# A change to a kernel

A Trainium2 kernel in raw Bass. Each change is traced through the code before it is run; then its result is given, and at the end why.

## The inputs

From the reference program:

~~~python
kernel_name = 'mk_xattn_seq_d1_seqx_r4_994c63'
~~~

The reference program's inputs, by name, type and shape:

~~~text
x: float32 [4, 1024, 256]
ctx_1024: float32 [4, 154, 256]
L0_xattn_W_qkv: float32 [256, 768]
L0_xattn_W_self_out: float32 [256, 256]
L0_xattn_W_q: float32 [256, 256]
L0_xattn_W_kv: float32 [256, 512]
L0_xattn_W_cross_out: float32 [256, 256]
L0_xattn_W1: float32 [256, 1024]
L0_xattn_b1: float32 [1024]
L0_xattn_W2: float32 [1024, 256]
L0_xattn_b2: float32 [256]
L0_xattn_ln1_scale: float32 [256]
L0_xattn_ln1_bias: float32 [256]
L0_xattn_ln2_scale: float32 [256]
L0_xattn_ln2_bias: float32 [256]
L0_xattn_ln3_scale: float32 [256]
L0_xattn_ln3_bias: float32 [256]
~~~

## The kernel

This version passes the check below. Parts that the changes do not touch are left out, as marked.

~~~python
from contextlib import ExitStack
import concourse.bass as bass
from concourse import mybir
ALU = mybir.AluOpType
ACT = mybir.ActivationFunctionType
AX = mybir.AxisListType
F32 = mybir.dt.float32
BF16 = mybir.dt.bfloat16
F32R = mybir.dt.float32r
P = 128
EPS = 1e-6
MASKED = -1e30
# ... lines 13 to 16 left out
):
    B, L, D = x.shape
    LX = ctx_in.shape[1]
    F = w1.shape[1]
    H, DK = 16, 16
    SCALE = float(DK) ** -0.5
    KC = D // P
    FC = F // P
    HF = 512
    TT = HF // P
    NV = DK + 1
    KPX = LX // 2
    NPART = 3
# ... lines 30 to 34 left out
    MROWS = P - NPART
    ONES_BF2 = 1.0019378662109375
    def dram(name, shape, dt):
        return nc.dram_tensor(name, shape, dt, kind="Internal").ap()
# ... lines 39 to 52 left out
    with ExitStack() as ctx:
        def sb(name, shape, dt=F32):
            return ctx.enter_context(nc.sbuf_tensor(name, shape, dt))
        def sem(name):
            return ctx.enter_context(nc.semaphore(name))
        bank = ctx.enter_context(nc.psum_tensor("bank", [P, 8, HF], F32))
        wqkv_sb = sb("wqkv_sb", [P, KC, 3 * D])
        wso_sb = sb("wso_sb", [P, KC, D])
# ... lines 61 to 66 stand in the diff
        b2_sb = sb("b2_sb", [P, D])
        lns_sb = sb("lns_sb", [P, 3, KC])
        lnb_sb = sb("lnb_sb", [P, 3, KC])
        ident = sb("ident", [P, P])
        ident_bf = sb("ident_bf", [P, P], BF16)
        causal_bf = sb("causal_bf", [P, P], BF16)
# ... lines 73 to 76 left out
        xt = sb("xt", [P, 2, TT, D])
# ... lines 78 to 83 left out
        nxT = sb("nxT", [P, 2, KC, HF])
# ... lines 85 to 91 left out
        mx = sb("mx", [P, 2, 2, 32])
        mxc = sb("mxc", [P, 2, 32])
        nm = sb("nm", [32, 2, NPART, P], BF16)
        nmf = sb("nmf", [32, P])
# ... lines 96 to 100 left out
        with ExitStack() as room:
            def sb_room(name, shape, dt=F32):
                return room.enter_context(nc.sbuf_tensor(name, shape, dt))
            NPT = 16
            probs = sb_room("probs", [P, NPT, HF])
            parts = probs[:, 0:6, :].rearrange("p a t -> p (a t)").bitcast(BF16).rearrange("p (s c t) -> p s c t", s=4, c=NPART)
# ... lines 107 to 117 stand in the diff
        hT_hi, hT_lo = sb("hT_hi", [P, FC, HF], F32R), sb("hT_lo", [P, FC, HF], F32R)
        w1_hi, w1_lo = sb("w1_hi", [P, KC, F], F32R), sb("w1_lo", [P, KC, F], F32R)
        w2_hi, w2_lo = sb("w2_hi", [P, FC, D], F32R), sb("w2_lo", [P, FC, D], F32R)
# ... lines 121 to 132 stand in the diff
        class Dense:
            def __init__(self, n, sums, stored):
                self.x_in = [sem(f"{n}_x_in{i}") for i in range(2)]
# ... lines 136 to 141 left out
                self.rstd_ready = sem(f"{n}_rstd_ready")
# ... lines 143 to 152 left out
        A, C, E = Dense("A", False, 4), Dense("C", True, 2), Dense("E", True, 0)
        x1_stored = [sem(f"x1_stored{i}") for i in range(2)]
        v_ready, v_evac = sem("v_ready"), sem("v_evac")
        v_stored = [sem(f"v_stored{i}") for i in range(2)]
        cx_in, ctp_ready, cxT_ready = sem("cx_in"), sem("ctp_ready"), sem("cxT_ready")
# ... lines 158 to 167 left out
        class Attention:
# ... lines 169 to 221 left out
            def tile_use(self, v, n):
                if isinstance(v, int) and v == 0:
                    return n
                return (self.MT + 1) * v + n - (n < self.M0)
            def turn_use(self, v):
# ... lines 227 to 232 stand in the diff
        def order_heads(copy, dst, src, c, done):
            for k in range(KC):
                (copy)(
                    dst[:, k, P * c:P * c + P].rearrange("p (g d i) -> p g d i", g=2, d=DK),
                    src[:, k, P * c:P * c + P].rearrange("p (i g d) -> p g d i", g=2, d=DK)).then_inc(done, 1)
        def keys_of(a, w):
            return k_st[w][:, :, :].rearrange("p i t -> p (i t)")[:, 0:4 * a.nk].rearrange("p (i t) -> p i t", i=4)
        def fill_stacks(eng, w, filled):
            for st, value in ((q_st[w], 0.0), (k_st[w], ONES_BF2)):
                eng.memset(st[KROWS:P, :, :].rearrange("p i t -> p (i t)").bitcast(F32), value).then_inc(filled, 1)
# ... lines 243 to 253 left out
        def _(sp):
# ... lines 255 to 267 left out
            def store_a(b, more):
                if more:
                    for hf in range(2):
                        sp.wait_ge(A.nx_ready, 2 * b + hf + 1)
                        load_x(A, x, b + 1, hf)
                for hf in range(2):
                    for s in range(4):
                        dst = (q_parts, k_parts)[s // 2]
                        sp.wait_ge(A.parts_ready, 10 * b + 4 * hf + s + 1)
                        sp.dma_start(one(dst, 2 * b + s % 2).rearrange("u s p t -> p (u s) t")[:, :, HF * hf:HF * hf + HF],
                                     parts[:, s]).then_inc(A.parts_stored[s], 16)
                    sp.wait_ge(v_evac, 2 + 5 * b + 2 * hf + 2)
                    sp.dma_start(tokens(v_aug, b, hf),
                                 vst[:, hf].rearrange("p t h e -> p t (h e)")).then_inc(v_stored[hf], 16)
                if more:
                    sp.wait_ge(ctp_ready, b + 1)
                    load_ctx(b + 1)
                for c in range(2):
                    sp.wait_ge(A.parts_ready, 10 * b + 8 + c + 1)
                    sp.dma_start(one(kx_parts, 2 * b + c).rearrange("u s p t -> p (u s) t"),
                                 partsx[:, c]).then_inc(px_stored[c], 16)
# ... lines 289 to 295 stand in the diff
                for side, st, src, n in (("q", q_st, a.q_dram, L), ("k", k_st, a.k_dram, a.nk)):
                    for r, first, count in RUNS[side] if side in sides else ():
                        rows = one(src, u).rearrange("u s (g d i) t -> (u s) g d (i t)", g=2, d=DK)[:, w % 2]
                        rows = rows[first:first + count] if side == "k" else rows[first:first + 1].to_broadcast([count, DK, 4 * n])
                        sp.dma_start(st[w][DK * r:DK * (r + count), :, :].rearrange("p i t -> p (i t)")[:, 0:4 * n],
                                     rows).then_inc(a.stack_in[w], 16)
# ... lines 302 to 304 left out
                             one(a.v_dram, v0 // 4 + b).rearrange("b (k p) (c e) -> p (b k) c e", p=a.kp, c=2)[:, :, c]
                             ).then_inc(a.v_in[c], 16)
            for s in range(4):
# ... lines 308 to 313 stand in the diff
            for s in range(2):
                sp.wait_ge(v_stored[s], 16 + 16 * B)
                sp.wait_ge(px_stored[s], 16 + 16 * B)
            sp.wait_ge(vx_stored, 16 + 16 * B)
            def attention(a, then):
                def rows(v0, b):
                    v, par = v0 + 4 * b, v0 % 2
                    sp.wait_ge(a.nm_ready, v + 1)
                    sp.dma_start(max_rows[par].rearrange("s r t -> r s t"), nm[:, par]).then_inc(a.rows_out[par], 16)
                    sp.wait_ge(a.rows_out[par], 16 * (v0 // 2 + 2 * b + 1))
# ... lines 324 to 430 left out
        def _(pe):
            def transposes(ph, n, hf, b0):
                pe.wait_ge(ph.nx_ready, n + 1)
                for k in range(KC):
                    for t in range(TT):
                        last = pe.transpose(bank[:, b0 + k, P * t:P * t + P], nx[:, hf, t, P * k:P * k + P], ident[:, :])
                    last.then_inc(ph.tp_ready, 1)
            def project(dst, w, cols, src):
# ... lines 439 to 515 stand in the diff
                    m = a.s_banks[(4 * (a.NS * v0 + s) + i) % a.SB]
                    if s == 0 and i == 0:
                        pe.wait_ge(a.rows_in[v0 % 2], 16 * (v0 // 2 + 2 * b + 1))
                    pe.wait_ge(a.exp_done, 4 * (a.NS * v + s) + i + 1)
                    pe.matmul(bank[0:a.kp, m, 0:n], keys_of(a, w)[:, i, a.kp * kb:a.kp * kb + a.kp],
                              q_st[w][:, i, lo:lo + n], start=True, stop=True).then_inc(a.st_ready, 1)
                def weigh(v0, b, s):
                    v, w = v0 + 4 * b, v0 % 4
                    hf, kb, lo, n = a.steps[s]
# ... lines 525 to 532 left out
                    for i in range(4):
                        pt = (4 * (a.NS * v0 + s) + i) % NPT
                        col = 8 * NV * kb + NV * (2 * i + w % 2)
                        last = pe.matmul(bank[32 * i:32 * i + 32, a.acc[hf % a.AB], lo - HF * hf:lo - HF * hf + n],
                                         v_cur[w // 2][0:a.kp, col:col + 32],
                                         probs[0:a.kp, pt, 0:n], start=(kb == 0), stop=(s == a.last[hf]))
                    last.then_inc(a.pv_done, 1)
                def slot(q, b):
                    v0, s = q // a.NS, q % a.NS
                    some = list(a.beside[s]) if v0 + 2 < 4 * B else []
                    for i in range(4):
# ... lines 544 to 564 stand in the diff
                pe.wait_ge(ph.x_in[hf], 32 * b + 32)
                for i in range(2):
                    pe.wait_ge(ph.xn_done, 2 + 2 * n + i - 1)
                    for t in range(2 * i, 2 * i + 2):
                        for k in range(KC):
                            last = pe.matmul(bank[:, i, D * (t % 2):D * (t % 2) + D], cT[:, hf, k, P * t:P * t + P], w[:, k, :],
                                             start=(k == 0), stop=(k == KC - 1))
                    last.then_inc(ph.o_ready, 1)
            def dense_c(b, more):
                for hf in range(2):
                    n = 2 * b + hf
                    transposes(C, n, hf, 2)
                    if more:
                        out_project(C, wso_sb, b + 1, hf)
                    pe.wait_ge(C.nxT_ready, 2 * n + 2)
                    for c in range(2):
                        pe.wait_ge(C.rest_ready, 2 + 2 * n + c - 1)
# ... lines 582 to 589 stand in the diff
                dense_c(b, True)
# ... lines 591 to 602 stand in the diff
                for i in range(2):
                    pe.wait_ge(E.xn_done, 2 + 2 * n + i - 1)
                    for t in range(2 * i, 2 * i + 2):
                        last = product(bank[:, i, D * (t % 2):D * (t % 2) + D],
                                       [(cT_hi[:, hf, k, P * t:P * t + P], cT_lo[:, hf, k, P * t:P * t + P], wco_hi[:, k, :],
                                         wco_lo[:, k, :]) for k in range(KC)])
                    last.then_inc(E.o_ready, 1)
            def dense_e(b, more):
                for hf in range(2):
# ... lines 612 to 623 left out
                    for i in range(2):
                        pe.wait_ge(y_done, 2 + 2 * n + i - 1)
                        for t in range(2 * i, 2 * i + 2):
                            last = product(bank[:, 6 + i, D * (t % 2):D * (t % 2) + D],
# ... lines 628 to 637 left out
            with pe.Fori(0, B - 1) as b:
# ... lines 639 to 641 left out
        def _(act):
            act.dma_start(wqkv_sb[:, :, :], w_qkv.rearrange("(k p) n -> p k n", p=P)).then_inc(w_in, 16)
            act.dma_start(wkv_sb[:, :, :], w_kv.rearrange("(k p) n -> p k n", p=P)).then_inc(w_in, 16)
            with nc.allow_non_contiguous_dma(reason="vectors of 256 and 1024 elements"):
                for i, (s, z) in enumerate(((ln1_s, ln1_b), (ln2_s, ln2_b), (ln3_s, ln3_b))):
                    act.dma_start(lns_sb[:, i, :], s.rearrange("(k p) -> p k", p=P)).then_inc(w_in, 16)
# ... lines 648 to 654 stand in the diff
            act.sem_inc(SA.exp_done, SA.SB)
            act.sem_inc(XA.exp_done, XA.SB)
            def scaled(ph, i, n, hf, b0):
                for k in range(KC):
                    act.wait_ge(ph.tp_ready, 2 * n + k + 1)
                    act.activation(nxT[:, hf, k, :], bank[:, b0 + k, :], ACT.Identity, bias=lnb_sb[:, i, k:k + 1],
                                   scale=lns_sb[:, i, k:k + 1]).then_inc(ph.nxT_ready, 1)
            act.wait_ge(w_in, 16 * 9)
            act.wait_ge(ones_ok, 6)
            def high(ph, use, dst, src):
                act.wait_ge(ph.p_ready, use + 1)
                act.copy(dst, src).then_inc(ph.hi_ready, 1)
            def middle(ph, prime, use, dst, src):
                act.wait_ge(ph.rest_ready, prime + use + 1)
                act.copy(dst, src).then_inc(ph.mid_done, 1)
            def values_a(b, hf, i):
                act.wait_ge(v_ready, 5 * b + 2 * hf + i + 1)
                for t in range(2 * i, 2 * i + 2):
# ... lines 673 to 695 stand in the diff
                for c in range(2):
                    middle(A, 10, 10 * b + 8 + c, partsx[:, c, 1, :], restx[:, c])
                act.wait_ge(vx_stored, 16 * b + 16)
                act.wait_ge(v_ready, 5 * b + 5)
                for kb in range(2):
# ... lines 701 to 711 stand in the diff
                    if v0 >= 4 * B:
                        return
                    v = v0 + 4 * b
                    n = a.steps[s][3]
                    step = a.NS * v + s
                    act.wait_ge(a.pv_done, step + 1)
                    for i in range(4):
                        act.wait_ge(a.st_ready, 4 * step + i + 1)
                        use = 4 * (a.NS * v0 + s) + i
                        act.activation(probs[0:a.kp, use % NPT, 0:n], bank[0:a.kp, a.s_banks[use % a.SB], 0:n], ACT.Exp,
# ... lines 722 to 759 left out
        def _(dve):
# ... lines 761 to 774 left out
            def moments(ph, src, n, hf):
                for t in range(TT):
                    last = dve.bn_stats(stats[:, hf, t, :], src[:, hf, t, :])
# ... lines 778 to 780 left out
                for t in range(TT):
                    last = dve.bn_aggr(mv[:, hf, t, :], stats[:, hf, t, :])
                last.then_inc(ph.var_ready, 1)
            def normalize(ph, src, n, hf):
                dve.wait_ge(ph.rstd_ready, n + 1)
                for t in range(TT):
                    last = dve.tensor_scalar(nx[:, hf, t, :], src[:, hf, t, :], mv[:, hf, t, 0:1], rstd[:, hf, t:t + 1],
                                             ALU.subtract, ALU.mult)
                last.then_inc(ph.nx_ready, 1)
# ... lines 790 to 831 stand in the diff
                    dve.wait_ge(a.pv_done, PROBS_STEPS + a.NS * v + a.last[hf] + 1)
                    dve.transpose(oT[:, hf].rearrange("p c d -> p (c d)"), bank[:, a.acc[hf % a.AB], :]).then_inc(a.acc_free, 1)
                def invert(v0, b, hf):
                    n = 2 * (v0 + 4 * b) + hf
                    dve.wait_ge(a.acc_free, 2 + n + 1)
                    dve.reciprocal(rs[:, hf, :], oT[:, hf, :, DK]).then_inc(a.rs_done, 1)
# ... lines 838 to 842 left out
                def slot(q, b):
                    v0, s = q // a.NS, q % a.NS
# ... lines 845 to 856 stand in the diff
                            turn_sums(v1, b, hf)
                        v1, s1 = divmod(q - TAIL, a.NS)
# ... lines 859 to 874 stand in the diff
                dve.wait_ge(w_high, n)
                dve.tensor_tensor(lo[:, :, :], w[:, :, :], hi[:, :, :].bitcast(F32), ALU.subtract).then_inc(w_low, 1)
            attention(SA)
            def residual(ph, b, hf, per=16):
                n = 2 * b + hf
                dve.wait_ge(ph.x_in[hf], per * b + per)
                for i in range(2):
                    dve.wait_ge(ph.o_ready, 2 * n + i + 1)
                    dve.tensor_tensor(xn[:, hf, 2 * i:2 * i + 2, :], xt[:, hf, 2 * i:2 * i + 2, :],
                                      bank[:, i, :].rearrange("p (t d) -> p t d", t=2), ALU.add).then_inc(ph.xn_done, 1)
# ... lines 885 to 948 left out
        def _(pool):
# ... lines 950 to 963 left out
            def deviation(ph, n, hf):
                pool.wait_ge(ph.var_ready, n + 1)
                pool.tensor_tensor(veps[:, hf, :], mv[:, hf, :, 1], eps_sb[:, :], ALU.add).then_inc(ph.eps_done, 1)
                pool.wait_ge(ph.eps_done, n + 1)
                pool.tensor_tensor(rstd[:, hf, :], veps[:, hf, :], minus_half[:, :], ALU.pow).then_inc(ph.rstd_ready, 1)
            def lowest(ph, use, src, mid, low):
                pool.wait_ge(ph.mid_done, use + 1)
                pool.tensor_tensor(low, src, mid, ALU.subtract).then_inc(ph.parts_ready, 1)
            def dense_a(b, more):
                for hf in range(2):
                    for s in range(4):
                        lowest(A, 10 * b + 4 * hf + s, rest[:, s], parts[:, s, 1, :], parts[:, s, 2, :])
                        if s == 1 and more:
# ... lines 977 to 997 stand in the diff
                def mask(v0, b, s):
                    for p in range(2):
                        use = 4 * (a.NS * v0 + s) + 2 * p
                        pool.wait_ge(a.exp_done, a.SB + use + 2 + 4 * b * 4 * a.NS)
                        pool.sem_inc(a.exp_seen, 1)
                        tri = probs[:, use % NPT:use % NPT + 2, 0:P]
                        pool.affine_select(out=tri, in_=tri, compare_op=ALU.is_ge, fill=0.0, base=0,
                                           pattern=[[0, 2], [1, P]], channel_multiplier=-1).then_inc(a.mask_done, 1)
                def negated_parts(v0, b):
                    v, par = v0 + 4 * b, v0 % 2
# ... lines 1008 to 1037 left out
            def dense_c(b, more):
                for hf in range(2):
                    n = 2 * b + hf
                    if more:
                        deviation(C, n + 2, hf)
                    for c in range(2):
                        lowest(C, 2 * n + c, rest[:, c], parts[:, c, 1, :], parts[:, c, 2, :])
            for hf in range(2):
                deviation(C, hf, hf)
            with pool.Fori(0, B - 1) as b:
# ... lines 1048 to 1054 stand in the diff
                pool.tensor_tensor(xt[:, hf], xn[:, hf], b2_sb[:, :].unsqueeze(1).to_broadcast([P, TT, D]),
                                   ALU.add).then_inc(xb_ready, 1)
            def dense_e(b, more):
                for hf in range(2):
                    n = 2 * b + hf
                    for f in range(FC):
                        pool.wait_ge(h_hi, FC * n + f + 1)
                        pool.tensor_tensor(hT_lo[:, f, :], hT[:, f % HRING, :], hT_hi[:, f, :].bitcast(F32), ALU.subtract).then_inc(h_lo, 1)
                    if hf == 0 or more:
# ... lines 1064 to 1084 left out
    shape = arrays["in_x_dram"].shape
# ... lines 1086 to 1089 left out
~~~

## The check

Each version is built for the chip and then run in the instruction-level simulator with its race detector on. The run must end, and the outputs must be finite and agree with the reference within bounds. A version can fail by a data race, a semaphore race, a deadlock, NaN or inf, wrong values, a read of memory that it has not written, or a refusal by the build. The simulator fills memory that was never written with NaN and refuses most reads of bytes that still belong to an earlier tile.

## Change 1, to the kernel above

~~~diff
--- before.py
+++ after.py
@@ -61,6 +61,12 @@
         wq_sb = sb("wq_sb", [P, KC, D])
         wkv_sb = sb("wkv_sb", [P, KC, 2 * D])
         wco_sb = sb("wco_sb", [P, KC, D])
+        with ExitStack() as early:
+            def sb_early(name, shape):
+                return early.enter_context(nc.sbuf_tensor(name, shape, F32R))
+            wqk_hi, wqk_lo = sb_early("wqk_hi", [P, KC, 2 * D]), sb_early("wqk_lo", [P, KC, 2 * D])
+            wv_hi, wv_lo = sb_early("wv_hi", [P, KC, D]), sb_early("wv_lo", [P, KC, D])
+            wkx_hi, wkx_lo = sb_early("wkx_hi", [P, KC, D]), sb_early("wkx_lo", [P, KC, D])
         w1_sb = sb("w1_sb", [P, KC, F])
         w2_sb = sb("w2_sb", [P, FC, D])
         b1_sb = sb("b1_sb", [P, FC])
@@ -107,11 +113,11 @@
             rest = probs[:, FC:FC + 4, :]
             stacks = [(sb_room(f"q_st{w}", [P, 4, L], BF16), sb_room(f"k_st{w}", [P, 4, L], BF16)) for w in range(4)]
             q_st, k_st = [q for q, _ in stacks], [k for _, k in stacks]
-            wqk_sb = sb_room("wqk_sb", [P, KC, 2 * D])
+            wvx_hi, wvx_lo = sb_room("wvx_hi", [P, KC, D], F32R), sb_room("wvx_lo", [P, KC, D], F32R)
             wqx_sb = sb_room("wqx_sb", [P, KC, D])
-            wkx_sb = sb_room("wkx_sb", [P, KC, D])
             cx = sb_room("cx", [KPX, 2, D])
             cxT = sb_room("cxT", [P, KC, LX])
+            cxT_hi, cxT_lo = sb_room("cxT_hi", [P, KC, LX], F32R), sb_room("cxT_lo", [P, KC, LX], F32R)
             partsx = sb_room("partsx", [P, KC, NPART, LX], BF16)
             restx = sb_room("restx", [P, KC, LX])
             vstx = sb_room("vstx", [KPX, 2, H, NV])
@@ -121,12 +127,13 @@
         cT_hi, cT_lo = sb("cT_hi", [P, 2, KC, HF], F32R), sb("cT_lo", [P, 2, KC, HF], F32R)
         nxT_hi, nxT_lo = sb("nxT_hi", [P, 2, KC, HF], F32R), sb("nxT_lo", [P, 2, KC, HF], F32R)
         wco_hi, wco_lo = sb("wco_hi", [P, KC, D], F32R), sb("wco_lo", [P, KC, D], F32R)
-        sb("unused", [P, KC, D, 2])
         HRING = 4
         hT = sb("hT", [P, HRING, HF])
         w_in = sem("w_in")
         w_late = sem("w_late")
-        w_ordered, w_ordered_late = sem("w_ordered"), sem("w_ordered_late")
+        w_high_a, w_low_a, w_ordered = sem("w_high_a"), sem("w_low_a"), sem("w_ordered")
+        w_ffn = sem("w_ffn")
+        nxT_high_a, nxT_low_a, cxT_high, cxT_low = sem("nxT_high_a"), sem("nxT_low_a"), sem("cxT_high"), sem("cxT_low")
         consts_ok = sem("consts_ok")
         pool_const = sem("pool_const")
         ones_ok, st_filled = sem("ones_ok"), sem("st_filled")
@@ -227,6 +234,9 @@
                 return (self.MT + 1) * (v + 1) - 1 + self.M0 * (v < 4 * B - 1)
         SA = Attention("S", True, P, L // P, q_parts, k_parts, v_aug, self_ctx, [0, 1, 2], [3], [4, 5, 6, 7])
         XA = Attention("X", False, KPX, 2, qx_parts, kx_parts, vx_aug, cross_ctx, [0, 1, 2, 3], [4], [5, 6, 7])
+        EARLY_BANKS = 2
+        early_slots = [[], [], []] + [
+            [(x // SA.MT, x % SA.MT) for x in range(2 * SA.MT * i // 21, 2 * SA.MT * (i + 1) // 21)] for i in range(21)]
         LAG = 2
         TAIL = LAG + 1
         PROBS_STEPS = NPT // 4
@@ -289,7 +299,7 @@
                 sp.wait_ge(v_evac, 2 + 5 * b + 5)
                 sp.dma_start(one(vx_aug, b).rearrange("b (k p) e -> p (b k) e", p=KPX),
                              vstx[:, :].rearrange("p k h e -> p k (h e)")).then_inc(vx_stored, 16)
-            with sp.Fori(0, B - 1) as b:
+            with sp.Fori(0, B - 2) as b:
                 store_a(b, True)
             def load_stacks(a, v0, b, sides="qk"):
                 w, u = v0 % 4, v0 // 2 + 2 * b
@@ -308,6 +318,7 @@
                 sp.wait_ge(A.parts_stored[s], 16 + 16 * 2)
             for v in range(3):
                 load_stacks(SA, v, 0)
+            store_a(B - 2, True)
             store_a(B - 1, False)
             for s in range(4):
                 sp.wait_ge(A.parts_stored[s], 16 + 16 * 2 * B)
@@ -439,77 +450,104 @@
                 for k in range(KC):
                     last = pe.matmul(dst, w[:, k, cols], src[:, k, :], start=(k == 0), stop=(k == KC - 1))
                 return last
+            def product(dst, terms):
+                for j, (a_hi, a_lo, b_hi, b_lo) in enumerate(terms):
+                    pe.matmul(dst, a_hi, b_lo, start=(j == 0), stop=False)
+                    pe.matmul(dst, a_lo, b_hi, start=False, stop=False)
+                    last = pe.matmul(dst, a_hi, b_hi, start=False, stop=(j == len(terms) - 1))
+                return last
+            def max_tile(a, v0, b, n, ring):
+                v, w = v0 + 4 * b, v0 % 4
+                blocks, k0, keys, _ = a.tiles[n]
+                use, m = a.tile_use(v, n), a.m_banks[a.tile_use(v0, n) % ring]
+                if n == 0:
+                    pe.wait_ge(a.stack_in[w], 16 * 2 * NPART * (v0 // 4 + b + 1))
+                    if v0 == 3 and a is SA:
+                        pe.wait_ge(st_filled, 6)
+                if v0 or n >= ring:
+                    pe.wait_ge(a.m_free, use - ring + 1)
+                for j, (i, qb) in enumerate(divmod(x, 8) for x in blocks):
+                    masked = a.causal and k0 + keys == P * (qb + 1)
+                    last = pe.matmul(bank[:, m, keys * j:keys * j + keys], q_st[w][0:MROWS, i, P * qb:P * qb + P],
+                                     keys_of(a, w)[0:MROWS, i, k0:k0 + keys], start=True, stop=not masked)
+                    if masked:
+                        last = pe.matmul(bank[:, m, keys * j + keys - P:keys * j + keys], ident_bf[:, :], causal_bf[:, :],
+                                         start=False, stop=True)
+                last.then_inc(a.m_ready, 1)
+            def turn(a, v0, b, ring):
+                v, par = v0 + 4 * b, v0 % 2
+                use, m = a.turn_use(v0) + 4 * b * (a.MT + 1), a.m_banks[a.turn_use(v0) % ring]
+                if a.causal:
+                    pe.wait_ge(a.mxc_ready, v + 1)
+                pe.wait_ge(a.m_free, use - (min(a.M0, ring - 1) if v0 < 4 * B - 1 else 0))
+                src = mxc[:, par] if a.causal else mx[:, par, 0]
+                pe.transpose(bank[0:32, m, 0:P], src, ident[:, :]).then_inc(a.m_ready, 1)
+            def first_tiles(a, tiles, ring):
+                for v, n in tiles:
+                    max_tile(a, v, 0, n, ring)
+                    if v == 1 and n == a.M0 - 1:
+                        turn(a, 0, 0, ring)
             pe.wait_ge(w_in, 16 * 9)
             pe.wait_ge(consts_ok, 3)
             def values_a(b, hf, i):
                 pe.wait_ge(v_evac, 2 + 5 * b + ((0, -1), (1, 2))[hf][i])
                 for t in range(2 * i, 2 * i + 2):
-                    for k in range(KC):
-                        last = pe.matmul(bank[:, 6 + i, D * (t % 2):D * (t % 2) + D], nxT[:, hf, k, P * t:P * t + P],
-                                         wqkv_sb[:, k, 2 * D:3 * D], start=(k == 0), stop=(k == KC - 1))
+                    last = product(bank[:, 6 + i, D * (t % 2):D * (t % 2) + D],
+                                   [(nxT_hi[:, hf, k, P * t:P * t + P], nxT_lo[:, hf, k, P * t:P * t + P], wv_hi[:, k, :],
+                                     wv_lo[:, k, :]) for k in range(KC)])
                 last.then_inc(v_ready, 1)
-            def dense_a(b, more):
+            def dense_a(b, more, early=None):
+                def between(hf, j):
+                    if early:
+                        first_tiles(SA, early[6 * hf + j], EARLY_BANKS)
                 for hf in range(2):
                     n = 2 * b + hf
-                    pe.wait_ge(A.nxT_ready, 2 * n + 2)
+                    if hf:
+                        pe.wait_ge(cxT_ready, b + 1)
+                    if hf == 0 or more:
+                        transposes(A, n + 1, 1 - hf, 0)
+                    pe.wait_ge(w_low_a, 2 * D // P * KC)
+                    pe.wait_ge(nxT_low_a, KC * n + KC)
                     for s in range(4):
-                        before = 10 * b + s if hf else 10 * b - 10 + (8 if s < 2 else 4) + s
-                        pe.wait_ge(A.rest_ready, 10 + before + 1)
-                        project(bank[:, 2 + s], wqk_sb, slice(P * s, P * s + P), nxT[:, hf]).then_inc(A.p_ready, 1)
+                        use = 10 * b + 4 * hf + s
+                        pe.wait_ge(A.rest_ready, 10 + use - 1)
+                        product(bank[:, 2 + s % 2], [(wqk_hi[:, k, P * s:P * s + P], wqk_lo[:, k, P * s:P * s + P],
+                                                      nxT_hi[:, hf, k, :], nxT_lo[:, hf, k, :]) for k in range(KC)]
+                                ).then_inc(A.p_ready, 1)
+                        between(hf, s)
                     if hf == 0:
+                        pe.wait_ge(A.nxT_ready, KC * n + 2 * KC)
                         pe.wait_ge(cx_in, 16 * b + 16)
                         for k in range(KC):
                             for kb in range(2):
                                 last = pe.transpose(bank[:, 0, LX * k + KPX * kb:LX * k + KPX * kb + KPX],
                                                     cx[:, kb, P * k:P * k + P], ident[0:KPX, 0:KPX])
                         last.then_inc(ctp_ready, 1)
-                    values_a(b, hf, 0)
-                    if hf == 0:
-                        pe.wait_ge(cxT_ready, b + 1)
-                    if hf == 0 or more:
-                        transposes(A, n + 1, 1 - hf, 0)
-                    values_a(b, hf, 1)
-                pe.wait_ge(w_ordered_late, 2 * KC)
+                    pe.wait_ge(w_low_a, (2 * D // P + 1) * KC)
+                    for i in range(2):
+                        values_a(b, hf, i)
+                        between(hf, 4 + i)
+                pe.wait_ge(w_low_a, (3 * D // P + 2) * KC)
+                pe.wait_ge(cxT_low, b + 1)
                 for c in range(2):
-                    pe.wait_ge(A.rest_ready, 10 + 10 * b + 4 + c + 1)
-                    project(bank[:, 2 + c, 0:LX], wkx_sb, slice(P * c, P * c + P), cxT).then_inc(A.p_ready, 1)
+                    pe.wait_ge(A.rest_ready, 10 + 10 * b + 8 + c - 1)
+                    product(bank[:, 2 + c, 0:LX], [(wkx_hi[:, k, P * c:P * c + P], wkx_lo[:, k, P * c:P * c + P],
+                                                    cxT_hi[:, k, :], cxT_lo[:, k, :]) for k in range(KC)]).then_inc(A.p_ready, 1)
                 pe.wait_ge(v_evac, 2 + 5 * b + 3)
                 for kb in range(2):
-                    for k in range(KC):
-                        last = pe.matmul(bank[0:KPX, 6, D * kb:D * kb + D], cxT[:, k, KPX * kb:KPX * kb + KPX],
-                                         wkv_sb[:, k, D:2 * D], start=(k == 0), stop=(k == KC - 1))
+                    ks = slice(KPX * kb, KPX * kb + KPX)
+                    last = product(bank[0:KPX, 6, D * kb:D * kb + D],
+                                   [(cxT_hi[:, k, ks], cxT_lo[:, k, ks], wvx_hi[:, k, :], wvx_lo[:, k, :]) for k in range(KC)])
                 last.then_inc(v_ready, 1)
             transposes(A, 0, 0, 0)
-            pe.wait_ge(w_ordered, 4 * KC)
-            with pe.Fori(0, B - 1) as b:
+            with pe.Fori(0, B - 2) as b:
                 dense_a(b, True)
-            dense_a(B - 1, False)
+            pe.wait_ge(ones_ok, 6)
+            pe.wait_ge(st_filled, 4)
+            dense_a(B - 2, True, early_slots[:12])
+            dense_a(B - 1, False, early_slots[12:])
             def attention(a):
                 pe.sem_inc(a.pv_done, PROBS_STEPS)
-                def max_tile(v0, b, n):
-                    v, w = v0 + 4 * b, v0 % 4
-                    blocks, k0, keys, _ = a.tiles[n]
-                    use, m = a.tile_use(v, n), a.m_banks[a.tile_use(v0, n) % a.MB]
-                    if n == 0:
-                        pe.wait_ge(a.stack_in[w], 16 * 2 * NPART * (v0 // 4 + b + 1))
-                    if v0 or n >= a.MB:
-                        pe.wait_ge(a.m_free, use - a.MB + 1)
-                    for j, (i, qb) in enumerate(divmod(x, 8) for x in blocks):
-                        masked = a.causal and k0 + keys == P * (qb + 1)
-                        last = pe.matmul(bank[:, m, keys * j:keys * j + keys], q_st[w][0:MROWS, i, P * qb:P * qb + P],
-                                         keys_of(a, w)[0:MROWS, i, k0:k0 + keys], start=True, stop=not masked)
-                        if masked:
-                            last = pe.matmul(bank[:, m, keys * j + keys - P:keys * j + keys], ident_bf[:, :], causal_bf[:, :],
-                                             start=False, stop=True)
-                    last.then_inc(a.m_ready, 1)
-                def turn(v0, b):
-                    v, par = v0 + 4 * b, v0 % 2
-                    use, m = a.turn_use(v0) + 4 * b * (a.MT + 1), a.m_banks[a.turn_use(v0) % a.MB]
-                    if a.causal:
-                        pe.wait_ge(a.mxc_ready, v + 1)
-                    pe.wait_ge(a.m_free, use - (min(a.M0, a.MB - 1) if v0 < 4 * B - 1 else 0))
-                    src = mxc[:, par] if a.causal else mx[:, par, 0]
-                    pe.transpose(bank[0:32, m, 0:P], src, ident[:, :]).then_inc(a.m_ready, 1)
                 def scores(v0, b, s, i):
                     v, w = v0 + 4 * b, v0 % 4
                     hf, kb, lo, n = a.steps[s]
@@ -544,21 +582,17 @@
                         if v0 < 4 * B:
                             scores(v0, b, s, i)
                         for n in some[(len(some) * i + 3) // 4:(len(some) * (i + 1) + 3) // 4]:
-                            max_tile(v0 + 2, b, n)
+                            max_tile(a, v0 + 2, b, n, a.MB)
                         if i == 1 and 0 <= q - LAG < 4 * B * a.NS:
                             weigh((q - LAG) // a.NS, b, (q - LAG) % a.NS)
                         if i == 1 and s == 0 and v0 + 1 < 4 * B:
-                            turn(v0 + 1, b)
-                for v in range(2):
-                    for n in range(a.MT):
-                        max_tile(v, 0, n)
-                        if v and n == a.M0 - 1:
-                            turn(0, 0)
+                            turn(a, v0 + 1, b, a.MB)
+                if a is XA:
+                    first_tiles(a, [(v, n) for v in range(2) for n in range(a.MT)], a.MB)
+                pe.wait_ge(a.m_free, 2 * a.MT + 1)
                 sequence(pe, a, slot)
             pe.wait_ge(v_evac, 2 + 5 * B)
             pe.wait_ge(A.rest_ready, 10 + 10 * B)
-            pe.wait_ge(ones_ok, 6)
-            pe.wait_ge(st_filled, 6)
             attention(SA)
             def out_project(ph, w, b, hf):
                 n = 2 * b + hf
@@ -582,8 +616,8 @@
                         project(bank[:, 4 + c], wqx_sb, slice(P * c, P * c + P), nxT[:, hf]).then_inc(C.p_ready, 1)
             pe.wait_ge(SA.acc_free, 2 + 2 * 4 * B)
             pe.wait_ge(SA.exp_done, SA.SB + 4 * 4 * B * SA.NS)
-            pe.wait_ge(w_late, 16 * 6)
-            pe.wait_ge(w_ordered_late, 4 * KC)
+            pe.wait_ge(w_late, 16 * 4)
+            pe.wait_ge(w_ordered, 2 * KC)
             out_project(C, wso_sb, 0, 0)
             out_project(C, wso_sb, 0, 1)
             with pe.Fori(0, B - 1) as b:
@@ -591,12 +625,6 @@
             dense_c(B - 1, False)
             pe.wait_ge(C.rest_ready, 2 + 2 * 2 * B)
             attention(XA)
-            def product(dst, terms):
-                for j, (a_hi, a_lo, b_hi, b_lo) in enumerate(terms):
-                    pe.matmul(dst, a_hi, b_lo, start=(j == 0), stop=False)
-                    pe.matmul(dst, a_lo, b_hi, start=False, stop=False)
-                    last = pe.matmul(dst, a_hi, b_hi, start=False, stop=(j == len(terms) - 1))
-                return last
             def out_project_e(b, hf):
                 n = 2 * b + hf
                 pe.wait_ge(c_lo, n + 1)
@@ -648,7 +676,7 @@
                     act.dma_start(lnb_sb[:, i, :], z.rearrange("(k p) -> p k", p=P)).then_inc(w_in, 16)
                 act.dma_start(b1_sb[:, :], b1.rearrange("(k p) -> p k", p=P)).then_inc(w_in, 16)
             act.dma_start(b2_sb[:, :], b2.partition_broadcast(P)).then_inc(w_late, 16)
-            for dst, src in ((wso_sb, w_self_out), (wq_sb, w_q), (wco_sb, w_cross_out), (w1_sb, w1), (w2_sb, w2)):
+            for dst, src in ((wso_sb, w_self_out), (wq_sb, w_q), (wco_sb, w_cross_out)):
                 act.dma_start(dst[:, :, :], src.rearrange("(k p) n -> p k n", p=P)).then_inc(w_late, 16)
             act.sem_inc(v_evac, 2)
             act.sem_inc(h_evac, 2)
@@ -673,23 +701,32 @@
                     last = act.copy(vst[:, hf, t, :, 0:DK],
                                     bank[:, 6 + i, D * (t % 2):D * (t % 2) + D].rearrange("p (h d) -> p h d", d=DK))
                 last.then_inc(v_evac, 1)
+            def tokens_high(n, hf, k):
+                act.wait_ge(A.nxT_ready, KC * n + k + 1)
+                act.copy(nxT_hi[:, hf, k, :], nxT[:, hf, k, :]).then_inc(nxT_high_a, 1)
             def dense_a(b, more):
                 for hf in range(2):
                     n = 2 * b + hf
+                    ahead = hf == 0 or more
                     for s in range(4):
                         act.wait_ge(A.parts_stored[s], 16 * n + 16)
-                        high(A, 10 * b + 4 * hf + s, parts[:, s, 0, :], bank[:, 2 + s, :])
+                        high(A, 10 * b + 4 * hf + s, parts[:, s, 0, :], bank[:, 2 + s % 2, :])
+                        if s == 0 and ahead:
+                            scaled(A, 0, n + 1, 1 - hf, 0)
                         if s:
                             middle(A, 10, 10 * b + 4 * hf + s - 1, parts[:, s - 1, 1, :], rest[:, s - 1])
+                        if s in (1, 2) and ahead:
+                            tokens_high(n + 1, 1 - hf, s - 1)
                     if hf == 0:
                         act.wait_ge(ctp_ready, b + 1)
                         act.copy(cxT[:, :, :], bank[:, 0, 0:KC * LX].rearrange("p (k t) -> p k t", k=KC)).then_inc(cxT_ready, 1)
                     middle(A, 10, 10 * b + 4 * hf + 3, parts[:, 3, 1, :], rest[:, 3])
+                    if hf == 0:
+                        act.wait_ge(cxT_ready, b + 1)
+                        act.copy(cxT_hi[:, :, :], cxT[:, :, :]).then_inc(cxT_high, 1)
                     act.wait_ge(v_stored[hf], 16 * b + 16)
-                    values_a(b, hf, 0)
-                    if hf == 0 or more:
-                        scaled(A, 0, n + 1, 1 - hf, 0)
-                    values_a(b, hf, 1)
+                    for i in range(2):
+                        values_a(b, hf, i)
                 for c in range(2):
                     act.wait_ge(px_stored[c], 16 * b + 16)
                     high(A, 10 * b + 8 + c, partsx[:, c, 0, :], bank[:, 2 + c, 0:LX])
@@ -701,11 +738,21 @@
                     last = act.copy(vstx[:, kb, :, 0:DK], bank[0:KPX, 6, D * kb:D * kb + D].rearrange("p (h d) -> p h d", d=DK))
                 last.then_inc(v_evac, 1)
             for c in range(4):
-                order_heads(act.copy, wqk_sb, wqkv_sb, c, w_ordered)
+                order_heads(act.copy, wqk_hi, wqkv_sb, c, w_high_a)
+            for k in range(KC):
+                act.copy(wv_hi[:, k, :], wqkv_sb[:, k, 2 * D:3 * D]).then_inc(w_high_a, 1)
             scaled(A, 0, 0, 0, 0)
+            for k in range(KC):
+                tokens_high(0, 0, k)
+            for c in range(2):
+                order_heads(act.copy, wkx_hi, wkv_sb, c, w_high_a)
+            for k in range(KC):
+                act.copy(wvx_hi[:, k, :], wkv_sb[:, k, D:2 * D]).then_inc(w_high_a, 1)
             with act.Fori(0, B - 1) as b:
                 dense_a(b, True)
             dense_a(B - 1, False)
+            for dst, src in ((w1_sb, w1), (w2_sb, w2)):
+                act.dma_start(dst[:, :, :], src.rearrange("(k p) n -> p k n", p=P)).then_inc(w_ffn, 16)
             def attention(a):
                 def slot(q, b):
                     v0, s = q // a.NS, q % a.NS
@@ -790,42 +837,68 @@
             def split(ph, use, dst, src, hi):
                 dve.wait_ge(ph.hi_ready, use + 1)
                 dve.tensor_tensor(dst, src, hi, ALU.subtract).then_inc(ph.rest_ready, 1)
-            def norm_a(b, hf):
+            def max_tile(a, v0, b, n, ring):
+                v, par = v0 + 4 * b, v0 % 2
+                blocks, _, keys, part = a.tiles[n]
+                use, m = a.tile_use(v, n), a.m_banks[a.tile_use(v0, n) % ring]
+                dve.wait_ge(a.m_ready, use + 1)
+                dve.tensor_reduce(mx[:, par, part, blocks.start:blocks[-1] + 1:blocks.step],
+                                  bank[:, m, 0:len(blocks) * keys].rearrange("p (q k) -> p q k", k=keys), AX.X, ALU.max
+                                  ).then_inc(a.m_free, 1)
+                if a.causal and n == a.MT - 1:
+                    dve.wait_ge(a.m_free, use + 1)
+                    dve.tensor_tensor(mxc[:, par], mx[:, par, 0], mx[:, par, 1], ALU.max).then_inc(a.mxc_ready, 1)
+            def negate(a, v0, b, ring):
+                v = v0 + 4 * b
+                use, m = a.turn_use(v0) + 4 * b * (a.MT + 1), a.m_banks[a.turn_use(v0) % ring]
+                if v0:
+                    dve.wait_ge(a.nm_ready, v)
+                dve.wait_ge(a.m_ready, use + 1)
+                dve.tensor_scalar(nmf[:, :], bank[0:32, m, 0:P], -1.0, None, ALU.mult).then_inc(a.m_free, 1)
+            def first_tiles(a, tiles, ring):
+                for v, n in tiles:
+                    max_tile(a, v, 0, n, ring)
+                    if v == 1 and n == a.M0 - 1:
+                        negate(a, 0, 0, ring)
+            def moments_a(b, hf):
                 dve.wait_ge(A.x_in[hf], 16 * b + 16)
                 moments(A, xt, 2 * b + hf, hf)
-                normalize(A, xt, 2 * b + hf, hf)
-            def dense_a(b, more):
-                for hf in range(2):
+            def tokens_low(n, hf, k):
+                dve.wait_ge(nxT_high_a, KC * n + k + 1)
+                dve.tensor_tensor(nxT_lo[:, hf, k, :], nxT[:, hf, k, :], nxT_hi[:, hf, k, :].bitcast(F32),
+                                  ALU.subtract).then_inc(nxT_low_a, 1)
+            def dense_a(b, more, early=None):
+                def between(hf, j):
+                    if early:
+                        first_tiles(SA, early[6 * hf + j], EARLY_BANKS)
+                for hf in range(2):
+                    n = 2 * b + hf
                     for s in range(4):
-                        split(A, 10 * b + 4 * hf + s, rest[:, s], bank[:, 2 + s, :], parts[:, s, 0, :])
+                        split(A, 10 * b + 4 * hf + s, rest[:, s], bank[:, 2 + s % 2, :], parts[:, s, 0, :])
+                        if s == 0 and more:
+                            moments_a(b + 1, hf)
+                        if s in (1, 2) and (hf == 0 or more):
+                            tokens_low(n + 1, 1 - hf, s - 1)
+                        between(hf, s)
                     if more:
-                        norm_a(b + 1, hf)
+                        normalize(A, xt, n + 2, hf)
+                    if hf == 0:
+                        dve.wait_ge(cxT_high, b + 1)
+                        dve.tensor_tensor(cxT_lo[:, :, :], cxT[:, :, :], cxT_hi[:, :, :].bitcast(F32), ALU.subtract).then_inc(cxT_low, 1)
+                    for i in range(2):
+                        between(hf, 4 + i)
                 for c in range(2):
                     split(A, 10 * b + 8 + c, restx[:, c], bank[:, 2 + c, 0:LX], partsx[:, c, 0, :])
             for hf in range(2):
-                norm_a(0, hf)
-            with dve.Fori(0, B - 1) as b:
+                moments_a(0, hf)
+                normalize(A, xt, hf, hf)
+            for k in range(KC):
+                tokens_low(0, 0, k)
+            with dve.Fori(0, B - 2) as b:
                 dense_a(b, True)
-            dense_a(B - 1, False)
+            dense_a(B - 2, True, early_slots[:12])
+            dense_a(B - 1, False, early_slots[12:])
             def attention(a):
-                def max_tile(v0, b, n):
-                    v, par = v0 + 4 * b, v0 % 2
-                    blocks, _, keys, part = a.tiles[n]
-                    use, m = a.tile_use(v, n), a.m_banks[a.tile_use(v0, n) % a.MB]
-                    dve.wait_ge(a.m_ready, use + 1)
-                    dve.tensor_reduce(mx[:, par, part, blocks.start:blocks[-1] + 1:blocks.step],
-                                      bank[:, m, 0:len(blocks) * keys].rearrange("p (q k) -> p q k", k=keys), AX.X, ALU.max
-                                      ).then_inc(a.m_free, 1)
-                    if a.causal and n == a.MT - 1:
-                        dve.wait_ge(a.m_free, use + 1)
-                        dve.tensor_tensor(mxc[:, par], mx[:, par, 0], mx[:, par, 1], ALU.max).then_inc(a.mxc_ready, 1)
-                def negate(v0, b):
-                    v = v0 + 4 * b
-                    use, m = a.turn_use(v0) + 4 * b * (a.MT + 1), a.m_banks[a.turn_use(v0) % a.MB]
-                    if v0:
-                        dve.wait_ge(a.nm_ready, v)
-                    dve.wait_ge(a.m_ready, use + 1)
-                    dve.tensor_scalar(nmf[:, :], bank[0:32, m, 0:P], -1.0, None, ALU.mult).then_inc(a.m_free, 1)
                 def turn_sums(v0, b, hf):
                     v = v0 + 4 * b
                     dve.wait_ge(a.oN_done, 2 + 2 * v + hf - 1)
@@ -845,12 +918,13 @@
                     some = a.beside[s] if v0 + 2 < 4 * B else []
                     cut = len(some) - len(some) // 2
                     if a is XA and v0 == 4 * B - 2 and s in (1, 2):
+                        dve.wait_ge(w_ffn, 16 * 2)
                         dve.wait_ge(a.st_ready, 4 * a.NS * v0)
                         weights_split(*((w1_sb, w1_hi, w1_lo, 2) if s == 1 else (w2_sb, w2_hi, w2_lo, 3)))
                     for n in some[:cut]:
-                        max_tile(v0 + 2, b, n)
+                        max_tile(a, v0 + 2, b, n, a.MB)
                     if s == 0 and v0 + 1 < 4 * B:
-                        negate(v0 + 1, b)
+                        negate(a, v0 + 1, b, a.MB)
                     for hf in range(2):
                         v1, s1 = divmod(q - LAG, a.NS)
                         if 0 <= v1 < 4 * B and s1 == a.last[hf]:
@@ -859,16 +933,13 @@
                         if v1 >= 0 and v1 % 2 and s1 == a.last[hf]:
                             turn_back(v1, b, hf)
                     for n in some[cut:]:
-                        max_tile(v0 + 2, b, n)
+                        max_tile(a, v0 + 2, b, n, a.MB)
                     for hf in range(2):
                         v1, s1 = divmod(q - LAG, a.NS)
                         if 0 <= v1 < 4 * B and s1 == a.last[hf]:
                             invert(v1, b, hf)
-                for v in range(2):
-                    for n in range(a.MT):
-                        max_tile(v, 0, n)
-                        if v and n == a.M0 - 1:
-                            negate(0, 0)
+                if a is XA:
+                    first_tiles(a, [(v, n) for v in range(2) for n in range(a.MT)], a.MB)
                 sequence(dve, a, slot)
             def weights_split(w, hi, lo, n):
                 dve.tensor_copy(hi[:, :, :], w[:, :, :]).then_inc(w_high, 1)
@@ -977,21 +1048,37 @@
                             deviation(A, 2 * (b + 1) + hf, hf)
                 for c in range(2):
                     lowest(A, 10 * b + 8 + c, restx[:, c], partsx[:, c, 1, :], partsx[:, c, 2, :])
-            for hf in range(2):
-                deviation(A, hf, hf)
-            pool.wait_ge(A.rstd_ready, 2)
-            for w in (2, 3):
-                fill_stacks(pool, w, st_filled)
-            pool.wait_ge(st_filled, 6)
-            pool.wait_ge(w_in, 16 * 9)
+            def weights_low(lo, raw, hi, use):
+                pool.wait_ge(w_high_a, use + 1)
+                pool.tensor_tensor(lo, raw, hi.bitcast(F32), ALU.subtract).then_inc(w_low_a, 1)
+            def heads_low(lo, raw, hi, c, use):
+                for k in range(KC):
+                    weights_low(lo[:, k, P * c:P * c + P].rearrange("p (g d i) -> p g d i", g=2, d=DK),
+                                raw[:, k, P * c:P * c + P].rearrange("p (i g d) -> p g d i", g=2, d=DK),
+                                hi[:, k, P * c:P * c + P].rearrange("p (g d i) -> p g d i", g=2, d=DK), use + k)
+            deviation(A, 0, 0)
+            for c in range(4):
+                heads_low(wqk_lo, wqkv_sb, wqk_hi, c, KC * c)
+            deviation(A, 1, 1)
+            for k in range(KC):
+                weights_low(wv_lo[:, k, :], wqkv_sb[:, k, 2 * D:3 * D], wv_hi[:, k, :], KC * 4 + k)
             for c in range(2):
-                order_heads(pool.tensor_copy, wkx_sb, wkv_sb, c, w_ordered_late)
+                heads_low(wkx_lo, wkv_sb, wkx_hi, c, KC * (5 + c))
+            for k in range(KC):
+                weights_low(wvx_lo[:, k, :], wkv_sb[:, k, D:2 * D], wvx_hi[:, k, :], KC * 7 + k)
+            pool.wait_ge(w_low_a, KC * 8)
+            fill_stacks(pool, 2, st_filled)
+            pool.wait_ge(st_filled, 4)
             with pool.Fori(0, B - 1) as b:
                 dense_a(b, True)
             dense_a(B - 1, False)
-            pool.wait_ge(w_late, 16 * 6)
+            pool.wait_ge(A.parts_ready, 10 * B)
+            pool.wait_ge(v_evac, 2 + 5 * B)
+            fill_stacks(pool, 3, st_filled)
+            pool.wait_ge(st_filled, 6)
+            pool.wait_ge(w_late, 16 * 4)
             for c in range(2):
-                order_heads(pool.tensor_copy, wqx_sb, wq_sb, c, w_ordered_late)
+                order_heads(pool.tensor_copy, wqx_sb, wq_sb, c, w_ordered)
             for a in (SA, XA):
                 pool.sem_inc(a.oN_done, 2)
             def attention(a):
@@ -1048,7 +1135,7 @@
                 dense_c(b, True)
             dense_c(B - 1, False)
             attention(XA)
-            pool.wait_ge(w_late, 16 * 6)
+            pool.wait_ge(w_late, 16 * 4)
             def ahead_e(n, hf):
                 deviation(E, n, hf)
                 pool.wait_ge(E.xn_done, 2 + 2 * n + 2)
~~~

### Trace

1. Hunks in order.
   - Six F32R weight tensors go into an `early` scope closed before `w1_sb`, `w2_sb`.
   - Room: `wqk_sb`, `wkx_sb` go; `wvx_hi/lo`, `cxT_hi/lo` come. `unused` goes. New semaphores.
   - `EARLY_BANKS = 2`, `early_slots` (24 lists, 3 empty).
   - SP: loop to B-2, stacks loaded, then `store_a(B-2)`, `store_a(B-1)`.
   - PE: `product` for projections, banks 2 + s % 2, transposes moved to the head of each half, early max tiles.
   - ACT: `tokens_high`, high weights, `w1`/`w2` loads moved after dense A on `w_ffn`.
   - DVE: `tokens_low`, `moments_a`, early tiles, `w_ffn` wait.
   - Pool: low weights, fill of stack 3 moved late, `w_late` counts 4.

2. The `early` bytes. With D = 256 and F = 1024 ("vectors of 256 and 1024 elements"): wqk 2 x 4096, wv 2 x 2048, wkx 2 x 2048, in all 16384 bytes. `w1_sb` and `w2_sb` are 8192 each, exactly the same 16384. Does the late DMA overwrite weights still being read? ACT starts it after `dense_a(B - 1, False)`, whose tail has `act.wait_ge(v_ready, 5 * b + 5)`. That increment is on PE's last matmul of phase A, and the Trainium skill states that matmuls complete in program order. Pool's reads and writes precede the `w_low_a` counts PE waited for. Closed. DVE reads them after `w_ffn` 32, both loads.

3. `nxT_hi/lo` now live during phase A though declared after the room. Their offset past the room's start: hT 32768 + w1 16384 + w2 16384 + cT 16384 = 81920, to 98304. In the room, probs take 32768 and each stack pair 16384 (L = 1024 by `divmod(x, 8)`), so pair 3 occupies 81920 to 98304. Is stack 3 touched in phase A? `load_stacks` runs for v in 0..2, early tiles use v 0 and 1, and Pool fills pair 3 only after `v_evac` 2 + 5B. PE waits `st_filled` 6 at v0 == 3. That overlay is ordered. Fill 2 gives the count 4 and fill 3 starts only after Pool saw 4, so the two levels do not mix. `wvx_hi/lo` at 98304 sits under `wco_hi/lo`, an E-phase name; no early write to that is printed. The room grows 6560 - 6144 = 416 bytes before alignment; the whole total cannot be formed.

4. Banks of the early tiles. Old A products used 2..5, new ones 2 and 3, values 6 and 7, transposes 0 and 1. Banks 4 and 5 are free, which fits a ring of 2 on a list beginning 4, 5; the constructor's naming is left out. Ring test: v = 0, n = 2 waits `m_free` use - 2 + 1 = 1, correct for the reuse of slot 0. Turn 0 has use MT + M0 and waits use - 1, correct. Before the ring becomes MB, `pe.wait_ge(a.m_free, 2 * a.MT + 1)` waits for every early use. Closed.

5. Steady products: use 10b + 4hf + s waits `rest_ready` 10 + use - 1, which with prime 10 means use - 1 splits done, so split use - 2 has read bank 2 + s % 2. For c = 0 of kx, use 8 needs split 6 (s = 2, bank 2). Correct. `tokens_high(n + 1)` overwrites the half read by values of n - 1; ACT has waited `p_ready` of n, after those matmuls. Closed.

6. Transposes into banks 0 and 1. The printed helper waits only `pe.wait_ge(ph.nx_ready, n + 1)` and then writes `bank[:, b0 + k, ...]`. The reader is `scaled`, which reads `bank[:, b0 + k, :]` and increments `nxT_ready`. Who holds transposes n + 1 until scaled n has read?
   - hf = 1: `pe.wait_ge(cxT_ready, b + 1)`; ACT's context copy follows `scaled` of the same half. Ordered.
   - hf = 0 with b >= 1: the previous product s = 3 of hf = 1 needed split s = 1, hence `high` s = 1, which ACT issues after `scaled` in its FIFO. Ordered.
   - hf = 0 with b = 0: PE runs `transposes(A, 0, 0, 0)`, enters the loop, skips `if hf:`, and runs `transposes(A, 1, 1, 0)` into the same banks 0 and 1.

7. Does anything order that first trip? The removed line `pe.wait_ge(A.nxT_ready, 2 * n + 2)` stood at the head of the half. Its replacement, `pe.wait_ge(nxT_low_a, KC * n + KC)`, comes after the transposes. The only wait in front is `nx_ready` >= 2, from DVE `normalize(A, xt, 1, 1)`. That needs `rstd_ready` 2, from Pool's `deviation(A, 1, 1)`, which follows `heads_low` for c 0..3 and so waits `w_high_a` up to 8. ACT makes those 8 increments in the wqk copies. Afterwards it still issues two wv copies and only then `scaled(A, 0, 0, 0, 0)`. Count 8 therefore says nothing about `scaled`. DVE places `tokens_low(0, 0, k)`, which would carry that order, after both normalizes. So PE's write of transposes 1 and ACT's read of transposes 0 in banks 0 and 1 share no semaphore path.

8. The hazard is also a bank conflict: the Trainium skill states that TensorE writing and ScalarE reading one bank and quadrant at once raises a collision and is not arbitrated. Pool's eight subtractions make the usual timing late, but that is no order. PE's earlier `w_in` and `consts_ok` waits do not involve `scaled` either.

9. Remaining places. Deadlock: stacks of batch 0 are loaded after B - 2 stored batches, and PE asks for them only in batch B - 2; with B at least 3 no cycle appears. Pool `tensor_tensor` operands are all SBUF, legal. `w_late` now has b2 and three weights, 4 x 16, matching its waits. `w_ordered` 2 * KC matches two head groups of wqx.

10. Forecast: the memory overlays, early rings and counts hold. The first-trip transposes into banks 0 and 1 stand unordered against `scaled(A, 0, ...)` on every schedule, as the wait formerly covering them moved below. A race report on PSUM is expected first. The remaining doubt is whether the long Pool chain hides it from the detector.

Verdict before the run: it fails with a data race (chance of passing: 16 in 100).

### Result

The version failed with a data race.

~~~text
PsumBankConflict: PSUM bank conflict (core 0): PE WRITE(bank) and the earlier Activation READ(bank) both use PSUM bank 0, partitions 0-31, and nothing orders them: the earlier instruction is Activation instruction #24 and engine PE is only synchronized with Activation instructions through #21.
Prior Instruction I-7139 : ACT Activation wait:S[A_tp_ready]>=1 out=[dt.float32@nxT_set:[[2048, 128], [1, 512]]] in=[dt.float32@bank_set:[[4096, 128], [1, 512]], dt.float32@lnb_sb_set:[[6, 128], [1, 1]], dt.float32@lns_sb_set:[[6, 128], [1, 1]], 0] func=ActivationFunctionType.Identity  update:S[A_nxT_ready]++1
Current Instruction I-999 :  PE Matmult wait:S[A_nx_ready]>=R[PE_tmp_996] out=[dt.float32@bank_set:[[4096, 128], [1, 128]]] in=[dt.float32@ident_set:[[128, 128], [1, 128]], dt.float32@nx_mem_set+1024:[[2206, 128], [1, 128]]] start_tensor_calc=True stop_tensor_calc=True is_transpose=True tile_size=(128, 128) tile_position=(0, 0) 
~~~

## Trying a fix

Steps 6 and 7 of the trace found this. Activation instruction #24, waiting `A_tp_ready` >= 1, is `scaled(A, 0, 0, 0, 0)` reading bank 0; PE's I-999, waiting `A_nx_ready`, is the first-trip `transposes(A, 1, 1, 0)`. PE knows Activation only through #21, so it needs the `nxT_ready` count first.

~~~diff
--- before.py
+++ after.py
@@ -503,4 +503,5 @@
                 for hf in range(2):
                     n = 2 * b + hf
+                    pe.wait_ge(A.nxT_ready, KC * n + KC)
                     if hf:
                         pe.wait_ge(cxT_ready, b + 1)
~~~

The count KC * n + KC is reached only when `scaled` has read both banks of half n, so the next transposes follow it. No cycle arises: `scaled` n needs transposes issued one half earlier, and `scaled` n + 1 increments only after this wait. Early rings and overlays recount correctly. What remains is a second fault hidden behind the first, in left-out lines such as the moments helper or the total of SBUF liveness. Chance of passing: 77 in 100.

The patched version passed the check.

The pass confirms that the added wait closes the reported race and that no further fault shows in this check; the patched version was not run on a chip. The patch cures the fault. It gives up only the unordered overlap of the first `scaled` with the second transposes. For `hf` = 1 the wait is redundant beside `cxT_ready`, for `hf` = 0 with `b` >= 1 it is redundant by the chain of step 6, and in the last half no transposes follow it. The printed lines show no other place to mend.

## Why change 1 failed

Deciding rule, from the message and the skill page: two engines on one PSUM bank and quadrant need an order, and a wait on the writer's input is none unless its chain passes the reader or a compute instruction (or an explicit drain) that the reader's engine issues after it. Before the change, `pe.wait_ge(A.nxT_ready, 2 * n + 2)` headed the half and supplied it. The Trainium skill says the hardware does not arbitrate, raises an error and can return wrong read data; a chip is exposed whenever the timing overlaps (not run).

The trace in hindsight. Steps 6 and 7 decided it: they name the first-trip transposes, banks 0 and 1, and the count 8 that precedes `scaled`.

Step 4's bank numbering rests on the left-out constructor. Step 8's remark on usual timing is a guess.

The result settles step 10's doubt: the Pool chain does not hide the race. The patched version differs only by the added wait, so the overlays, rings and counts of steps 2 to 5 and 9 pass the simulator's check there.

To carry over. When a PSUM writer is moved ahead of a wait, trace the first trip from the prologue: a wait on the writer's input count orders the reader only if the chain behind that count passes through the reader itself or a compute instruction (or an explicit drain) that its engine issues after it.
